# A change to a kernel

A Trainium2 kernel in Tile for eight cores. Each change is traced through the code before it is run; then its result is given, and at the end why.

## The inputs

From the reference program:

~~~python
kernel_name = 'mk_adaln_ffn_d2_seqx_r4_6e4a70'
~~~

The reference program's inputs, by name, type and shape, before any split over the cores:

~~~text
x: bfloat16 [64, 64, 256]
cond_512: bfloat16 [64, 128]
L0_cond_weight: bfloat16 [256, 256]
L0_cond_bias: bfloat16 [256]
L0_cond_affine_w: bfloat16 [256, 128]
L0_cond_affine_b: bfloat16 [256]
L0_ffn_w1: bfloat16 [1024, 256]
L0_ffn_conv_w: bfloat16 [1024, 1, 3]
L0_ffn_conv_b: bfloat16 [1024]
L0_ffn_w2: bfloat16 [256, 1024]
L1_cond_W_dec: bfloat16 [128, 7710]
L1_cond_b_dec: bfloat16 [7710]
L1_cond_V: bfloat16 [30, 256]
L1_ffn_W_fc: bfloat16 [1024, 256]
L1_ffn_ln_w: bfloat16 [1024]
L1_ffn_ln_b: bfloat16 [1024]
L1_ffn_W_proj: bfloat16 [256, 1024]
~~~

## The kernel

This version passes the check below. Lines that stand in the diff are not repeated here, as marked.

~~~python
# ... lines 1 to 3 stand in the diff
from concourse import mybir
from concourse.kernels.custom_comms.operand import get_peer_info
from concourse.libnrt import ArmIdentity, PhysicalAddress
A = mybir.AluOpType
AF = mybir.ActivationFunctionType
DT = mybir.dt
BF, F32, F16, I16 = DT.bfloat16, DT.float32, DT.float16, DT.int16
PSUM = bass.MemoryType.PSUM
POOL, SP = mybir.EngineType.Pool, mybir.EngineType.SP
# ... lines 13 to 19 stand in the diff
        arm = ArmIdentity(k, n=NARMS)
        table[(arm.node_id_4, arm.logical)] = arm.pa
    return table
def kernel(tc: tile.TileContext, ins: dict, outs: list) -> None:
    nc = tc.nc
    out = outs[0]
    v, s, g, pe = nc.vector, nc.scalar, nc.gpsimd, nc.tensor
    ranks = _ranks()
    PE_, ACT, DVE = mybir.EngineType.PE, mybir.EngineType.Activation, mybir.EngineType.DVE
    with (
        tc.tile_pool(name="const", bufs=1) as cp,
        tc.tile_pool(name="work", bufs=2) as wp,
        tc.tile_pool(name="pf", bufs=2, space=PSUM) as pf,
        tc.tile_pool(name="pc", bufs=2, space=PSUM) as pc,
# ... lines 34 to 39 stand in the diff
        def bank(pool, shape, dt=F32):
            per = 512 if dt == F32 else 1024
            n = int(np.prod(shape[1:]))
            assert n <= per
            t = pool.tile([128, per], dt, name=pool.name)[0:shape[0], 0:n]
            if len(shape) == 3:
                t = t.rearrange("p (a b) -> p a b", b=shape[2])
            elif len(shape) == 4:
                t = t.rearrange("p (a b c) -> p a b c", b=shape[2], c=shape[3])
            return t
        aff = T([128, 2, 128], BF, "aff")
# ... lines 51 to 143 stand in the diff
        wsq = T([128, 2, 256], BF, "wsq")
        st = T([128, 2, 8], F32, "st")
        st2 = T([128, 2, 8], BF, "st2")
# ... lines 147 to 173 stand in the diff
                pe.matmul(p[:, oc, :], lhsT=wsq[:, cc, oc * 128:(oc + 1) * 128], rhs=st2[:, cc, :], start=cc == 0, stop=cc == 1)
        dsq = T([128, 2, 8], F32, "dsq")
# ... lines 176 to 228 stand in the diff
            am = wp.tile([128, 2], F32, name="am")
            v.tensor_reduce(am[:], y[:], mybir.AxisListType.X, A.max, apply_absolute_value=True)
            v.tensor_scalar(am[:], am[:], 1.0 / 127, 256.0 / 127, A.mult, A.min)
            v.tensor_scalar(am[:], am[:], 1e-5 / 127, None, A.max)
# ... lines 233 to 255 stand in the diff
        def ffn1(n):
            h, jj = n // 4, n % 4
# ... lines 258 to 264 stand in the diff
                v.tensor_copy(dst, src)
            else:
                s.copy(dst, src)
        def conv(n):
            h, jj = n // 4, n % 4
            p = bank(pc, [128, 2, 256])
            for i in range(2):
                j = 2 * jj + i
                for k in range(3):
                    pe.matmul(p[:, i, :].rearrange("p (b q) -> p b q", q=64), lhsT=diag[:, j, k, :], rhs=hpad[:, j, 4 * h:4 * h + 4, k:k + 64], start=k == 0, stop=k == 2)
            for i in range(2):
                j = 2 * jj + i
                s.activation(hs[h][:, j, :], p[:, i, :], AF.Silu, bias=cbf[:, j:j + 1])
        def htr(n):
            h, jj = n // 4, n % 4
            if jj == 0:
                hT[h] = [bank(ph, [128, 1024], BF) for _ in range(2)]
            for t in range(2):
                for i in range(2):
                    j = 2 * jj + i
                    pe.transpose(hT[h][t][:, j * 128:(j + 1) * 128], hs[h][:, j, t * 128:(t + 1) * 128], ident[:])
        def hmax(n):
            h, jj = n // 4, n % 4
            if jj % 2:
                for t in range(2):
                    v.tensor_reduce(amh[h][:, t, jj // 2:jj // 2 + 1], hT[h][t][:, (jj - 1) * 256:(jj + 1) * 256], mybir.AxisListType.X, A.max, apply_absolute_value=True)
        hq, am2 = {}, {}
        def hquant(h):
            am = wp.tile([128, 2], F32, name="amx")
            v.tensor_tensor(am[:], amh[h][:, :, 0], amh[h][:, :, 1], A.max)
            v.tensor_scalar(am[:], am[:], 1.0 / 127, 1e-5 / 127, A.mult, A.max)
            sc = wp.tile([128, 2], F32, name="sch")
            v.reciprocal(sc[:], am[:])
            am2[h] = am
            for t in range(2):
# ... lines 300 to 350 stand in the diff
            for k in range(30):
                pe.matmul(p[:, k, :], lhsT=wv[:, cc, k, :], rhs=condT[:], start=True, stop=True)
            v.tensor_tensor(U[:, cc, :, 0:30].rearrange("p b k -> p k b"), p, bdec[:, cc, :].unsqueeze(2).to_broadcast([128, 30, 8]), A.add)
        def umat2():
            p = bank(pm, [30, 8])
            pe.matmul(p, lhsT=wdec[:, 7680:7710], rhs=condT[:], start=True, stop=True)
# ... lines 357 to 366 stand in the diff
        x1T = T([128, 2, 4, 128], BF, "x1T")
        zT = T([128, 4, 128], BF, "zT")
        qTs, s2s = {}, {}
        def hqT(t):
            pt = bank(pm, [128, 8, 128], F16)
            for j in range(8):
                pe.transpose(pt[:, j, :], hq[t][:, j * 128:(j + 1) * 128], identh[:])
            qT = wp.tile([128, 8, 128], BF, name="qT")
            v.tensor_scalar(qT[:], pt, -1536.0, 127.0, A.add, A.min)
            qTs[t] = qT
# ... lines 377 to 386 stand in the diff
            pt = bank(pm, [128, 2, 128], BF)
            for cc in range(2):
                pe.transpose(pt[:, cc, :], x1[:, t, cc * 128:(cc + 1) * 128], ident[:])
            v.tensor_copy(x1T[:, :, t, :], pt)
        def zmat(t):
            p = bank(pm, [128, 2, 64])
            for i in range(2):
                for cc in range(2):
                    pe.matmul(p[:, i, :], lhsT=U[:, cc, 2 * t + i, :], rhs=x1T[:, cc, t, i * 64:(i + 1) * 64], start=cc == 0, stop=cc == 1)
            v.tensor_tensor(zT[:, t, :].rearrange("k (b s) -> k b s", s=64), p, u256[:, 2 * t:2 * t + 2].unsqueeze(2).to_broadcast([128, 2, 64]), A.add)
        gt = T([128, 4, 8, 128], BF, "gt")
        g2 = T([128, 4, 8, 128], BF, "g2")
        o = T([128, 4, 256], BF, "o")
        pP, rs, nm = {}, {}, {}
        def fc(t):
            for a in range(2):
# ... lines 403 to 418 stand in the diff
            v.scalar_tensor_tensor(msq[:], nmu[:], nmu[:], lneps[:], A.mult, A.subtract)
            var = wp.tile([128, 1], F32, name="var")
            v.scalar_tensor_tensor(var[:], q, 2.0 ** -10, msq[:], A.mult, A.subtract)
            rstd = wp.tile([128, 1], F32, name="rstd")
            g.tensor_tensor(rstd[:], var[:], mhalf[:], A.pow)
# ... lines 424 to 539 stand in the diff
~~~

## The check

Each version is built for the chip and then run in the instruction-level simulator with its race detector on. The run must end, and the outputs must be finite and agree with the reference within bounds. A version can fail by a data race, a semaphore race, a deadlock, NaN or inf, wrong values, a read of memory that it has not written, or a refusal by the build. The simulator fills memory that was never written with NaN and refuses most reads of bytes that still belong to an earlier tile. Tile gives a tile its slot at its first write; tiles of one tag take their slots in the order in which the code first writes them, while other ready work may be reordered; a deadlock over slots is found when the kernel is built.

## Change 1, to the kernel above

~~~diff
--- before.py
+++ after.py
@@ -1,3 +1,4 @@
+import contextlib
 import numpy as np
 import concourse.bass as bass
 import concourse.tile as tile
@@ -13,7 +14,16 @@
 NARMS = 256
 def input_shard_spec():
     b = ("core_a", "core_b", "hbm")
-    return {"x": (b, None, None), "cond_512": (b, None)}
+    return {
+        "x": (b, None, None),
+        "cond_512": (b, None),
+        "L0_ffn_w1": (b, None),
+        "L0_ffn_w2": (None, b),
+        "L1_ffn_W_fc": (b, None),
+        "L1_ffn_W_proj": (None, b),
+        "L1_ffn_ln_w": (b,),
+        "L1_ffn_ln_b": (b,),
+    }
 def _ranks():
     table = {}
     for k in range(NARMS):
@@ -34,6 +44,7 @@
         tc.tile_pool(name="ph", bufs=2, space=PSUM) as ph,
         tc.tile_pool(name="pm", bufs=2, space=PSUM) as pm,
         tc.manual_schedule(engines={PE_, ACT, DVE, POOL, SP}),
+        contextlib.ExitStack() as es,
     ):
         def T(shape, dt, name):
             return cp.tile(shape, dt, name=name)
@@ -51,93 +62,124 @@
         cond = T([8, 128], BF, "cond")
         wt = T([128, 2, 256], BF, "wt")
         x = T([128, 4, 256], BF, "x")
-        w1 = T([128, 8, 256], BF, "w1")
-        w2 = T([128, 2, 1024], BF, "w2")
-        wfc = T([128, 8, 256], BF, "wfc")
-        wpj = T([128, 2, 1024], BF, "wpj")
+        wsh = [T([128, 256], BF, f"wsh{i}") for i in range(4)]
         wdec = T([128, 7710], BF, "wdec")
         V = T([30, 256], BF, "V")
-        cw = T([128, 24], BF, "cw")
+        cw = T([128, 8, 3], BF, "cw")
         cb = T([128, 8], BF, "cb")
-        lnw = T([128, 8], BF, "lnw")
-        lnb = T([128, 8], BF, "lnb")
+        lnw = T([128, 1], BF, "lnw")
+        lnb = T([128, 1], BF, "lnb")
         affb = T([128, 2], BF, "affb")
         biasB = T([128, 256], BF, "biasB")
         bdec = T([128, 2, 30], BF, "bdec")
         bdec2 = T([30, 1], BF, "bdec2")
-        w1src = ins["L0_ffn_w1"][:, :].rearrange("(p j) c -> p j c", p=128)
-        xsrc = ins["x"][:, :, :].rearrange("b s c -> (b s) c").rearrange("(t p) c -> p t c", p=128)
+        landm = [T([1, 8, n], F32, f"landm{n}") for n in (1, 3)]
+        land1 = T([128, 8, 256], BF, "land1")
+        land2 = T([128, 8, 256], BF, "land2")
+        land3 = T([128, 8, 642], BF, "land3")
+        land = [T([128, 8, 256], BF, f"land{t}") for t in range(4)]
+        junk = T([128, 512], BF, "junk")
+        epsd = T([128, 1], F32, "epsd")
+        cc_ = es.enter_context(tc.collective(
+            replica_groups=[list(range(8))],
+            shared_outs=[l[:] for l in [*landm, land1, land2, land3, *land]], sems=9))
+        nc.sync.dma_start(wsh[0][:], ins["L0_ffn_w1"][:, :])
+        s.dma_start(aff[:], ins["L0_cond_affine_w"][:, :].rearrange("(j p) w -> p j w", p=128))
         nc.sync.dma_start(cond[:], ins["cond_512"][:, :])
-        nc.sync.dma_start(aff[:], ins["L0_cond_affine_w"][:, :].rearrange("(j p) w -> p j w", p=128))
         s.dma_start(wt[:], ins["L0_cond_weight"][:, :].rearrange("(j p) c -> p j c", p=128))
-        nc.sync.dma_start(w1[:, 0:4, :], w1src[:, 0:4, :])
-        s.dma_start(w1[:, 4:8, :], w1src[:, 4:8, :])
-        nc.sync.dma_start(x[:], xsrc)
-        nc.sync.dma_start(w2[:], ins["L0_ffn_w2"][:, :].rearrange("(d p) h -> p d h", p=128))
-        nc.sync.dma_start(wfc[:], ins["L1_ffn_W_fc"][:, :].rearrange("(p j) c -> p j c", p=128))
-        nc.sync.dma_start(wpj[:], ins["L1_ffn_W_proj"][:, :].rearrange("(d p) h -> p d h", p=128))
-        nc.sync.dma_start(wdec[:], ins["L1_cond_W_dec"][:, :])
+        nc.sync.dma_start(x[:], ins["x"][:, :, :].rearrange("b s c -> (b s) c").rearrange("(t p) c -> p t c", p=128))
+        nc.sync.dma_start(wsh[1][:].rearrange("p (d h) -> p d h", d=2), ins["L0_ffn_w2"][:, :].rearrange("(d p) h -> p d h", p=128))
+        nc.sync.dma_start(wsh[2][:], ins["L1_ffn_W_fc"][:, :])
+        nc.sync.dma_start(wsh[3][:].rearrange("p (d h) -> p d h", d=2), ins["L1_ffn_W_proj"][:, :].rearrange("(d p) h -> p d h", p=128))
+        nc.sync.dma_start(wdec[:, 0:3840], ins["L1_cond_W_dec"][:, 0:3840])
+        nc.sync.dma_start(wdec[:, 3840:7710], ins["L1_cond_W_dec"][:, 3840:7710])
         nc.sync.dma_start(V[:], ins["L1_cond_V"][:, :])
         nc.sync.dma_start(bdec[:], ins["L1_cond_b_dec"][0:7680].rearrange("(c p k) -> p c k", p=128, k=30))
         nc.sync.dma_start(bdec2[:], ins["L1_cond_b_dec"][7680:7710].rearrange("(p o) -> p o", o=1))
-        nc.sync.dma_start(lnw[:], ins["L1_ffn_ln_w"][:].rearrange("(p j) -> p j", p=128))
-        nc.sync.dma_start(lnb[:], ins["L1_ffn_ln_b"][:].rearrange("(p j) -> p j", p=128))
+        nc.sync.dma_start(lnw[:], ins["L1_ffn_ln_w"][:].rearrange("(p o) -> p o", o=1))
+        nc.sync.dma_start(lnb[:], ins["L1_ffn_ln_b"][:].rearrange("(p o) -> p o", o=1))
         ident = T([128, 128], BF, "ident")
         identh = T([128, 128], F16, "identh")
         onesf = T([128, 128], F32, "onesf")
-        onesb = T([128, 1], BF, "onesb")
+        onesb = T([128, 128], BF, "onesb")
         mhalf = T([128, 1], F32, "mhalf")
         lneps = T([128, 1], F32, "lneps")
-        epsd = T([128, 1], F32, "epsd")
-        junk = T([128, 2048], BF, "junk")
-        hot = T([8, 512], BF, "hot")
+        hot = T([8, 8, 64], BF, "hot")
         Vp = T([128, 2, 128], BF, "Vp")
         U = T([128, 2, 8, 128], BF, "U")
         u256 = T([128, 8], F32, "u256")
         hpad = T([128, 8, 8, 66], BF, "hpad")
         diag = T([128, 8, 3, 128], BF, "diag")
-        W = T([128, 8, 257], BF, "W")
+        pay = T([128, 642], BF, "pay")
+        v.memset(junk[:], 0.0)
         v.memset(epsd[:], 1e-8)
         g.memset(ident[:], 0.0)
         g.affine_select(out=ident[:], in_=ident[:], compare_op=A.not_equal, fill=1.0, base=0, pattern=[[-1, 128]], channel_multiplier=1)
-        s.activation(junk[:, 0:1], epsd[:], AF.Sqrt)
+        s.activation(junk[0:1, 0:1], epsd[0:1, :], AF.Sqrt)
         g.dma_start(affb[:], ins["L0_cond_affine_b"][:].rearrange("(j p) -> p j", p=128))
-        g.dma_start(cw[:], ins["L0_ffn_conv_w"][:, :, :].rearrange("(p j) o k -> p (j o k)", p=128))
+        g.dma_start(cw[:], ins["L0_ffn_conv_w"][:, :, :].rearrange("(j p) o k -> p j (o k)", p=128))
         g.dma_start(biasB[:], ins["L0_cond_bias"][:].rearrange("(o c) -> o c", o=1).to_broadcast([128, 256]))
-        g.dma_start(cb[:], ins["L0_ffn_conv_b"][:].rearrange("(p j) -> p j", p=128))
-        v.memset(onesf[:], 2.0 ** -18)
+        g.dma_start(cb[:], ins["L0_ffn_conv_b"][:].rearrange("(j p) -> p j", p=128))
+        v.memset(onesf[:], 1.0)
         v.memset(onesb[:], 1.0)
         v.memset(mhalf[:], -0.5)
         v.memset(lneps[:], 1e-5)
         v.memset(hpad[:].rearrange("p j b s -> p (j b) s")[:, :, 0:66:65], 0.0)
         v.memset(Vp[:], 0.0)
-        v.memset(U[:], 0.0)
         v.memset(u256[:], 0.0)
-        v.memset(W[:, :, 256:257], 1.0)
-        g.memset(hot[:], 1.0)
-        g.affine_select(out=hot[:], in_=hot[:], compare_op=A.is_ge, fill=0.0, base=0, pattern=[[1, 512]], channel_multiplier=-64)
-        g.affine_select(out=hot[:], in_=hot[:], compare_op=A.is_ge, fill=0.0, base=63, pattern=[[-1, 512]], channel_multiplier=64)
-        g.affine_select(
-            out=diag[:].rearrange("p j k q -> p (j k) q"), in_=cw[:].unsqueeze(2).to_broadcast([128, 24, 128]),
-            compare_op=A.is_equal, fill=0.0, base=0, pattern=[[0, 24], [-1, 128]], channel_multiplier=1)
-        absacc = T([128, 16], F32, "absacc")
-        def abspart(w, i):
-            s.activation(junk[:, 0:int(np.prod(w.shape[1:]))], w, AF.Abs, accum_out=absacc[:, i:i + 1])
-        def mean(i0, n, name, op, eps):
-            ps = bank(pm, [128, 1])
-            for i in range(n):
-                pe.matmul(ps, lhsT=onesf[:], rhs=absacc[:, i0 + i:i0 + i + 1], start=i == 0, stop=i == n - 1)
-            m = T([128, 1], F32, name + "m")
-            r = T([128, 1], F32, name + "r")
-            v.tensor_scalar(m[:], ps, eps, None, op)
-            v.reciprocal(r[:], m[:])
-            return m, r
-        def quant(eng, dst, w, r, tmp):
-            eng.tensor_scalar(tmp, w, r, None if eng is v else 0.0, A.mult, *(() if eng is v else (A.add,)))
-            if eng is v:
-                eng.tensor_scalar(dst, tmp, -1.0, 1.0, A.max, A.min)
-            else:
-                eng.tensor_scalar(dst, tmp, 1.0, -1.0, A.min, A.max)
+        v.memset(pay[:, 384:385], 1.0)
+        v.memset(pay[:, 641:642], 0.0)
+        def warm(pool, n):
+            p = bank(pool, [128, 512])
+            for _ in range(n):
+                pe.matmul(p, lhsT=junkw[:], rhs=junk[:], start=True, stop=True)
+        junkw = T([128, 128], BF, "junkw")
+        v.memset(junkw[:], 0.0)
+        warm(pc, 4)
+        def diag_part(j0, j1):
+            n = (j1 - j0) * 3
+            g.affine_select(
+                out=diag[:, j0:j1].rearrange("p j k q -> p (j k) q"), in_=cw[:, j0:j1].rearrange("p j k -> p (j k)").unsqueeze(2).to_broadcast([128, n, 128]),
+                compare_op=A.is_equal, fill=0.0, base=0, pattern=[[0, n], [-1, 128]], channel_multiplier=1)
+        absacc = T([128, 4], F32, "absacc")
+        msend = T([128, 4], F32, "msend")
+        ms = T([128, 4], F32, "ms")
+        mr = T([128, 4], F32, "mr")
+        junk2 = T([128, 256], BF, "junk2")
+        def shard_abs(i):
+            s.activation(junk2[:], wsh[i][:], AF.Abs, accum_out=absacc[:, i:i + 1])
+        def send_mean(k):
+            i0, n = ((0, 1), (1, 3))[k]
+            p = bank(pm, [128, n])
+            pe.matmul(p, lhsT=onesf[:], rhs=absacc[:, i0:i0 + n], start=True, stop=True)
+            s.mul(msend[:, i0:i0 + n], p, 2.0 ** -18)
+            cc_.remote_dma_broadcast_einops(landm[k][:], msend[0:1, i0:i0 + n], remote_sem=cc_.sems[k], repeat="R p f -> S p R f")
+            cc_.wait_inc(cc_.sems[k], 16, acquire=[landm[k][:]])
+        def recv_mean(k):
+            i0, n = ((0, 1), (1, 3))[k]
+            p = bank(pm, [128, 8 * n])
+            pe.matmul(p, lhsT=onesf[0:1, :], rhs=landm[k][:].rearrange("p r n -> p (r n)"), start=True, stop=True)
+            v.tensor_reduce(ms[:, i0:i0 + n], p.rearrange("p (r n) -> p n r", n=n), mybir.AxisListType.X, A.add)
+            v.tensor_scalar(ms[:, k:k + 1], ms[:, k:k + 1], 1e-5, None, A.max)
+            if k:
+                v.tensor_scalar(ms[:, 2:4], ms[:, 2:4], 1e-6, None, A.add)
+            v.reciprocal(mr[:, i0:i0 + n], ms[:, i0:i0 + n])
+        qi4 = T([128, 4, 256], I16, "qi4")
+        q4 = T([128, 4, 256], BF, "q4")
+        def shard_quant(i):
+            v.tensor_scalar(qi4[:, i, :], wsh[i][:], mr[:, i:i + 1], None, A.mult)
+            v.tensor_scalar(q4[:, i, :], qi4[:, i, :], -1.0, 1.0, A.max, A.min)
+        def shard_tr(i):
+            p = bank(pm, [128, 2, 128], BF)
+            for d in range(2):
+                pe.transpose(p[:, d, :], q4[:, i, d * 128:(d + 1) * 128], ident[:])
+            return p.rearrange("p d q -> p (d q)")
+        w1s = T([128, 256], BF, "w1s")
+        w2s = T([128, 256], BF, "w2s")
+        fs = T([128, 2, 128], BF, "fs")
+        def share(k, dst, src):
+            cc_.remote_dma_broadcast_einops(dst[:], src[:], remote_sem=cc_.sems[k], repeat="R p f -> S p R f")
+            cc_.wait_inc(cc_.sems[k], 16, acquire=[dst[:]])
         affT = T([128, 2, 128], BF, "affT")
         condT = T([128, 8], BF, "condT")
         wT = T([128, 2, 256], BF, "wT")
@@ -147,27 +189,33 @@
         affbf = T([128, 2], F32, "affbf")
         cbf = T([128, 8], F32, "cbf")
         gain = float(1.0 / np.sqrt(128).astype(np.float32))
+        shard_abs(0)
         p = bank(pm, [128, 8], BF)
         pe.transpose(p, cond[:], ident[0:8, 0:8])
         v.tensor_copy(condT[:], p)
+        v.tensor_copy(hot[:], ident[0:8, 0:8].unsqueeze(2).to_broadcast([8, 8, 64]))
+        v.tensor_copy(identh[:], ident[:])
+        send_mean(0)
+        diag_part(0, 2)
         p = bank(pm, [128, 2, 128], BF)
         for j in range(2):
             pe.transpose(p[:, j, :], aff[:, j, :], ident[:])
         v.tensor_copy(affT[:], p)
-        v.tensor_copy(identh[:], ident[:])
         p2 = bank(pf, [128, 2, 256], BF)
         for cc in range(2):
             for oc in range(2):
                 pe.transpose(p2[:, cc, oc * 128:(oc + 1) * 128], wt[:, oc, cc * 128:(cc + 1) * 128], ident[:])
-        v.tensor_copy(wT[:], p2)
+        s.copy(wT[:], p2)
+        v.tensor_copy(affbf[:], affb[:])
         p = bank(pm, [128, 2, 8])
         for j in range(2):
             pe.matmul(p[:, j, :], lhsT=affT[:, j, :], rhs=condT[:], start=True, stop=True)
-        v.tensor_copy(affbf[:], affb[:])
         for j in range(2):
             v.tensor_scalar(st[:, j, :], p[:, j, :], gain, affbf[:, j:j + 1], A.mult, A.add)
         v.tensor_tensor(st2[:], st[:], st[:], A.mult)
         v.tensor_tensor(wsq[:], wT[:], wT[:], A.mult)
+        recv_mean(0)
+        shard_quant(0)
         p = bank(pm, [128, 2, 8])
         for oc in range(2):
             for cc in range(2):
@@ -176,53 +224,50 @@
         dcoT = T([128, 2, 8], BF, "dcoT")
         dco = T([8, 2, 128], BF, "dco")
         s.activation(dsq[:], p, AF.Sqrt, bias=epsd[:])
-        abspart(w1[:, 0:4, :], 0)
-        abspart(w1[:, 4:8, :], 1)
-        s.activation(junk[:, 0:1], epsd[:], AF.Silu)
+        xmT = T([128, 2, 8, 64], BF, "xmT")
+        def xm_half(h):
+            p = bank(pf, [128, 2, 2, 128], BF)
+            for cc in range(2):
+                for i in range(2):
+                    pe.transpose(p[:, cc, i, :], x[:, 2 * h + i, cc * 128:(cc + 1) * 128], ident[:])
+            for cc in range(2):
+                v.tensor_tensor(xmT[:, cc, 4 * h:4 * h + 4, :], p[:, cc].rearrange("p t (b s) -> p (t b) s", s=64), st[:, cc, 4 * h:4 * h + 4].unsqueeze(2).to_broadcast([128, 4, 64]), A.mult)
+        py, D = [], []
+        def xw_half(h):
+            p = bank(ph, [128, 2, 256])
+            py.append(p)
+            for i in range(2):
+                t = 2 * h + i
+                for cc in range(2):
+                    pe.matmul(p[:, i, :], lhsT=xmT[:, cc, 2 * t:2 * t + 2, :].rearrange("p b s -> p (b s)"), rhs=wT[:, cc, :], start=cc == 0, stop=cc == 1)
+        def d_half(h):
+            p = bank(pc, [128, 2, 256])
+            D.append(p)
+            for i in range(2):
+                t = 2 * h + i
+                pe.matmul(p[:, i, :], lhsT=hot[:].rearrange("b c s -> b (c s)")[:, t * 128:(t + 1) * 128], rhs=dco[:].rearrange("b o c -> b (o c)"), start=True, stop=True)
+        xm_half(0)
         with nc.allow_low_precision(reason="bf16 matmul operand"):
             v.reciprocal(dcoT[:], dsq[:])
         p = bank(pm, [8, 2, 128], BF)
         for oc in range(2):
             pe.transpose(p[:, oc, :], dcoT[:, oc, :], ident[:])
         v.tensor_copy(dco[:], p)
-        xmT = T([128, 2, 8, 64], BF, "xmT")
-        for cc in range(2):
-            p = bank(pf, [128, 4, 128], BF)
-            for t in range(4):
-                pe.transpose(p[:, t, :], x[:, t, cc * 128:(cc + 1) * 128], ident[:])
-            v.tensor_tensor(xmT[:, cc], p.rearrange("p t (b s) -> p (t b) s", s=64), st[:, cc, :].unsqueeze(2).to_broadcast([128, 8, 64]), A.mult)
-        q1i = T([128, 8, 256], I16, "q1i")
-        q1 = T([128, 8, 256], BF, "q1")
-        w1T = T([128, 2, 8, 128], BF, "w1T")
-        m1, r1 = mean(0, 2, "w1", A.max, 1e-5)
-        D = [bank(pc, [128, 2, 256]) for _ in range(2)]
-        for t in range(4):
-            pe.matmul(D[t // 2][:, t % 2, :], lhsT=hot[:, t * 128:(t + 1) * 128], rhs=dco[:].rearrange("b o c -> b (o c)"), start=True, stop=True)
-        Ds = T([128, 4, 256], F32, "Ds")
-        for h in range(2):
-            s.copy(Ds[:, 2 * h:2 * h + 2, :], D[h])
-        py = []
-        for h in range(2):
-            p = bank(ph, [128, 2, 256])
-            py.append(p)
-            for i in range(2):
-                t = 2 * h + i
-                for cc in range(2):
-                    pe.matmul(p[:, i, :], lhsT=xmT[:, cc, 2 * t:2 * t + 2, :].rearrange("p b s -> p (b s)"), rhs=wT[:, cc, :], start=cc == 0, stop=cc == 1)
-        def w1_half(a):
-            quant(v, q1[:, 4 * a:4 * a + 4, :], w1[:, 4 * a:4 * a + 4, :], r1[:], q1i[:, 4 * a:4 * a + 4, :])
-            p = bank(pf, [128, 2, 4, 128], BF)
-            for j in range(4):
-                for cc in range(2):
-                    pe.transpose(p[:, cc, j, :], q1[:, 4 * a + j, cc * 128:(cc + 1) * 128], ident[:])
-            s.copy(w1T[:, :, 4 * a:4 * a + 4, :], p)
+        s.copy(w1s[:], shard_tr(0))
+        share(2, land1, w1s)
+        xw_half(0)
+        d_half(0)
         xq = T([128, 4, 256], BF, "xq")
         xqT = T([128, 2, 4, 128], BF, "xqT")
         ys = {}
+        Ds = T([128, 4, 256], F32, "Ds")
         def y_half(h):
             y = wp.tile([128, 2, 256], F32, name="y")
-            v.tensor_tensor(y[:], py[h], Ds[:, 2 * h:2 * h + 2, :], A.mult)
-            (v if h == 0 else g).tensor_tensor(y[:], y[:], biasB[:].unsqueeze(1).to_broadcast([128, 2, 256]), A.add)
+            s.copy(Ds[:, 2 * h:2 * h + 2, :], D[h])
+            for i in range(2):
+                v.tensor_tensor(y[:, i, :], py[h][:, i, :], Ds[:, 2 * h + i, :], A.mult)
+            for i in range(2):
+                (v if h == 0 else g).tensor_tensor(y[:, i, :], y[:, i, :], biasB[:], A.add)
             ys[h] = y
         def xq_half(h):
             y = ys[h]
@@ -233,23 +278,31 @@
             sc = wp.tile([128, 2], F32, name="sc")
             v.reciprocal(sc[:], am[:])
             sd = wp.tile([128, 2], F32, name="sd")
-            v.tensor_scalar(sd[:], am[:], m1[:], None, A.mult)
+            v.tensor_scalar(sd[:], am[:], ms[:, 0:1], None, A.mult)
             pt = bank(pm, [128, 2, 2, 128], BF)
+            qi = wp.tile([128, 2, 256], I16, name="qi")
+            for i in range(2):
+                v.tensor_scalar(qi[:, i, :], y[:, i, :], sc[:, i:i + 1], 127.0, A.mult, A.min)
             for i in range(2):
                 t = 2 * h + i
-                qi = wp.tile([128, 256], I16, name="qi")
-                v.tensor_scalar(qi[:], y[:, i, :], sc[:, i:i + 1], 127.0, A.mult, A.min)
-                v.tensor_scalar(xq[:, t, :], qi[:], -127.0, sd[:, i:i + 1], A.max, A.mult)
+                v.tensor_scalar(xq[:, t, :], qi[:, i, :], -127.0, sd[:, i:i + 1], A.max, A.mult)
                 for cc in range(2):
                     pe.transpose(pt[:, cc, i, :], xq[:, t, cc * 128:(cc + 1) * 128], ident[:])
             s.copy(xqT[:, :, 2 * h:2 * h + 2, :], pt)
-        w1_half(0)
+        for i in (1, 2, 3):
+            shard_abs(i)
         y_half(0)
+        send_mean(1)
+        diag_part(2, 5)
+        xm_half(1)
+        xw_half(1)
+        d_half(1)
         xq_half(0)
-        w1_half(1)
+        recv_mean(1)
         y_half(1)
+        diag_part(5, 8)
         v.tensor_copy(cbf[:], cb[:])
-        abspart(w2[:], 2)
+        s.activation(junk[0:1, 0:1], epsd[0:1, :], AF.Silu)
         Fp, Cp, hT = {}, {}, {}
         hs = [T([128, 8, 256], BF, f"hs{h}") for h in range(2)]
         amh = [T([128, 2, 4], F32, f"amh{h}") for h in range(2)]
@@ -258,7 +311,7 @@
             p = bank(pf, [128, 2, 256])
             for i in range(2):
                 for cc in range(2):
-                    pe.matmul(p[:, i, :], lhsT=w1T[:, cc, 2 * jj + i, :], rhs=xqT[:, cc, 2 * h:2 * h + 2, :].rearrange("p t q -> p (t q)"), start=cc == 0, stop=cc == 1)
+                    pe.matmul(p[:, i, :], lhsT=land1[:, 2 * jj + i, cc * 128:(cc + 1) * 128], rhs=xqT[:, cc, 2 * h:2 * h + 2, :].rearrange("p t q -> p (t q)"), start=cc == 0, stop=cc == 1)
             dst = hpad[:, 2 * jj:2 * jj + 2, 4 * h:4 * h + 4, 1:65]
             src = p.rearrange("p i (b q) -> p i b q", q=64)
             if h == 0:
@@ -300,51 +353,32 @@
                 q = wp.tile([128, 1024], F16, name=f"hq{t}")
                 v.tensor_scalar(q[:], hT[h][t], sc[:, t:t + 1], 1536.0, A.mult, A.add)
                 hq[2 * h + t] = q
-        q2i = T([128, 2, 1024], I16, "q2i")
-        q2 = T([128, 2, 1024], BF, "q2")
-        w2T = T([128, 8, 256], BF, "w2T")
-        pT = T([128, 8, 256], BF, "pT")
-        fT = T([128, 2, 8, 128], BF, "fT")
-        G = T([128, 1024], BF, "G")
         B = T([128, 256], F32, "B")
         C = T([128, 256], F32, "C")
-        qpi = T([128, 2, 1024], I16, "qpi")
-        qp = T([128, 2, 1024], BF, "qp")
-        qfi = T([128, 8, 256], I16, "qfi")
-        qf = T([128, 8, 256], BF, "qf")
-        def colT(q, dst, jj, eng):
-            qv = q[:].rearrange("r d (p j) -> r d j p", j=8)
-            p = bank(pm, [128, 4, 2, 128], BF)
-            for i in range(4):
-                for d in range(2):
-                    pe.transpose(p[:, i, d, :], qv[:, d, 4 * jj + i, :], ident[:])
-            d_ = dst[:, 4 * jj:4 * jj + 4, :].rearrange("p i (d q) -> p i d q", d=2)
-            if eng is v:
-                v.tensor_copy(d_, p)
-            else:
-                s.copy(d_, p)
-        def fcT(jj, eng):
-            p = bank(pm, [128, 2, 4, 128], BF)
-            for j in range(4):
-                for cc in range(2):
-                    pe.transpose(p[:, cc, j, :], qf[:, 4 * jj + j, cc * 128:(cc + 1) * 128], ident[:])
-            if eng is v:
-                v.tensor_copy(fT[:, :, 4 * jj:4 * jj + 4, :], p)
-            else:
-                s.copy(fT[:, :, 4 * jj:4 * jj + 4, :], p)
-        def vT():
+        def prep_w2():
+            shard_quant(1)
+            s.copy(w2s[:], shard_tr(1))
+            share(3, land2, w2s)
+        def prep_fc():
             p = bank(pm, [128, 2, 30], BF)
             for cc in range(2):
                 pe.transpose(p[:, cc, :], V[:, cc * 128:(cc + 1) * 128], ident[0:30, 0:30])
             v.tensor_copy(Vp[:, :, 0:30], p)
-        def gmat(half, eng):
-            p = bank(pm, [128, 512])
+            shard_quant(2)
+            s.copy(fs[:].rearrange("p d q -> p (d q)"), shard_tr(2))
+            p = bank(pm, [128, 128])
             for cc in range(2):
-                pe.matmul(p, lhsT=Vp[:, cc, :], rhs=fT[:, cc, 4 * half:4 * half + 4, :].rearrange("p j q -> p (j q)"), start=cc == 0, stop=cc == 1)
-            if eng is v:
-                v.tensor_copy(G[:, half * 512:(half + 1) * 512], p)
-            else:
-                s.copy(G[:, half * 512:(half + 1) * 512], p)
+                pe.matmul(p, lhsT=Vp[:, cc, :], rhs=fs[:, cc, :], start=cc == 0, stop=cc == 1)
+            s.copy(pay[:, 0:128], p)
+        lnf = T([128, 2], F32, "lnf")
+        def prep_proj():
+            shard_quant(3)
+            v.tensor_copy(lnf[:, 0:1], lnw[:])
+            v.tensor_copy(lnf[:, 1:2], lnb[:])
+            p = shard_tr(3)
+            v.tensor_scalar(pay[:, 128:384], p, lnf[:, 0:1], None, A.mult)
+            v.tensor_scalar(pay[:, 385:641], p, lnf[:, 1:2], None, A.mult)
+            share(4, land3, pay)
         wv = wdec[:, 0:7680].rearrange("w (c i k) -> w c k i", c=2, k=30)
         def umat(cc):
             p = bank(pm, [128, 30, 8])
@@ -357,10 +391,10 @@
             bd2f = T([30, 1], F32, "bd2f")
             v.tensor_copy(bd2f[:], bdec2[:])
             v.tensor_scalar(u256[0:30, :], p, bd2f[:], None, A.add)
-        def bvec(vec, dst):
+        def bvec(c0, dst):
             p = bank(pm, [128, 256])
             for j in range(8):
-                pe.matmul(p, lhsT=vec[:, j:j + 1].to_broadcast([128, 128]), rhs=pT[:, j, :], start=j == 0, stop=j == 7)
+                pe.matmul(p, lhsT=onesb[:], rhs=land3[:, j, c0:c0 + 256], start=j == 0, stop=j == 7)
             v.tensor_copy(dst[:], p)
         x1 = T([128, 4, 256], BF, "x1")
         x1c = T([128, 4, 256], F32, "x1c")
@@ -377,10 +411,10 @@
         def ffn2(t):
             p = bank(pm, [128, 256])
             for j in range(8):
-                pe.matmul(p, lhsT=qTs[t][:, j, :], rhs=w2T[:, j, :], start=j == 0, stop=j == 7)
+                pe.matmul(p, lhsT=qTs[t][:, j, :], rhs=land2[:, j, :], start=j == 0, stop=j == 7)
             if t % 2 == 0:
                 s2 = wp.tile([128, 2], F32, name="s2")
-                v.tensor_scalar(s2[:], am2[t // 2][:], m2[:], None, A.mult)
+                v.tensor_scalar(s2[:], am2[t // 2][:], ms[:, 1:2], None, A.mult)
                 s2s[t // 2] = s2
             v.scalar_tensor_tensor(x1[:, t, :], p, s2s[t // 2][:, t % 2:t % 2 + 1], x[:, t, :], A.mult, A.add)
         def x1tr(t):
@@ -403,16 +437,16 @@
                 p = bank(pc if a else pf, [128, 4, 128])
                 for i in range(4):
                     j = 4 * a + i
-                    pe.matmul(p[:, i, :], lhsT=G[:, j * 128:(j + 1) * 128], rhs=zT[:, t, :], start=True, stop=True)
+                    pe.matmul(p[:, i, :], lhsT=land3[:, j, 0:128], rhs=zT[:, t, :], start=True, stop=True)
                 s.activation(gt[:, t, 4 * a:4 * a + 4, :], p, AF.Gelu)
                 v.tensor_tensor(g2[:, t, 4 * a:4 * a + 4, :], gt[:, t, 4 * a:4 * a + 4, :], gt[:, t, 4 * a:4 * a + 4, :], A.mult)
         def proj(t):
             p = bank(ph, [128, 272])
             for j in range(8):
-                pe.matmul(p[:, 0:257], lhsT=gt[:, t, j, :], rhs=W[:, j, :], start=j == 0, stop=j == 7)
+                pe.matmul(p[:, 0:257], lhsT=gt[:, t, j, :], rhs=land3[:, j, 128:385], start=j == 0, stop=j == 7)
             q = bank(pm, [128, 1])
             for j in range(8):
-                pe.matmul(q, lhsT=g2[:, t, j, :], rhs=onesb[:], start=j == 0, stop=j == 7)
+                pe.matmul(q, lhsT=g2[:, t, j, :], rhs=onesb[:, 0:1], start=j == 0, stop=j == 7)
             nmu = wp.tile([128, 1], F32, name="nmu")
             v.tensor_scalar(nmu[:], p[:, 256:257], -(2.0 ** -10), None, A.mult)
             msq = wp.tile([128, 1], F32, name="msq")
@@ -424,116 +458,98 @@
             e = wp.tile([128, 256], F32, name="e")
             v.scalar_tensor_tensor(e[:], B[:], nmu[:], p[:, 0:256], A.mult, A.add)
             v.scalar_tensor_tensor(o[:, t, :], e[:], rstd[:], x1c[:, t, :], A.mult, A.add)
-        land = [T([128, 8, 256], BF, f"land{t}") for t in range(4)]
         rows = out[:, :, :].rearrange("b s c -> (b s) c").rearrange("(r t p) c -> p r t c", t=4, p=128)
-        with tc.collective(replica_groups=[list(range(8))], shared_outs=[l[:] for l in land], sems=4) as cc_:
-            def send(t):
-                for arm in tc.SwitchCoreId([POOL], n=NARMS):
-                    r, node = arm.logical % 8, arm.node_id_4
-                    base = arm.logical - r
-                    root = ranks[(node, base)]
-                    if r:
-                        peer = get_peer_info(arm.pa, root)
-                        cc_.remote_dma(land[t][:, r, :], o[:, t, :], remote_sem=cc_.sems[t], pid=peer.peer_pid,
-                                       routing_id=peer.peer_routing_id, dma_engine_mask=peer.peer_dma_mask)
-                    else:
-                        if t == 0:
-                            cc_.wait_entry_barrier(synchronizes=[l[:] for l in land])
-                        inc = sum(get_peer_info(ranks[(node, base + q)], arm.pa).peer_dma_mask.bit_count() for q in range(1, 8))
-                        cc_.wait_inc(cc_.sems[t], inc, acquire=[land[t][:]])
-            def store(t):
-                for arm in tc.SwitchCoreId([SP], n=NARMS):
-                    if arm.logical % 8 == 0:
-                        nc.sync.dma_start(rows[:, 0, t, :], o[:, t, :])
-                        nc.sync.dma_start(rows[:, 1:8, t, :], land[t][:, 1:8, :])
-            ffn1(0)
-            ffn1(1)
-            conv(0)
-            m2, r2 = mean(2, 1, "w2", A.max, 1e-5)
-            quant(g, q2[:], w2[:], r2[:], q2i[:])
-            xq_half(1)
-            ffn1(2)
-            conv(1)
-            htr(0)
-            abspart(wfc[:, 0:4, :], 3)
-            ffn1(3)
-            conv(2)
-            htr(1)
-            hmax(1)
-            abspart(wfc[:, 4:8, :], 4)
-            conv(3)
-            htr(2)
-            ffn1(4)
-            mf, rf = mean(3, 2, "wf", A.add, 1e-6)
-            quant(g, qf[:], wfc[:], rf[:], qfi[:])
-            htr(3)
-            hmax(3)
-            ffn1(5)
-            conv(4)
-            hquant(0)
-            colT(q2, w2T, 0, v)
-            colT(q2, w2T, 1, s)
-            ffn1(6)
-            conv(5)
-            htr(4)
-            hqT(0)
-            abspart(wpj[:, 0, :], 5)
-            ffn1(7)
-            conv(6)
-            htr(5)
-            hmax(5)
-            hqT(1)
-            abspart(wpj[:, 1, :], 6)
-            ffn2(0)
-            conv(7)
-            htr(6)
-            mp, rp = mean(5, 2, "wp", A.add, 1e-6)
-            quant(g, qp[:], wpj[:], rp[:], qpi[:])
-            ffn2(1)
-            htr(7)
-            hmax(7)
-            s.activation(junk[:, 0:1], epsd[:], AF.Gelu)
-            hquant(1)
-            x1tr(0)
-            hqT(2)
-            x1tr(1)
-            umat(0)
-            hqT(3)
-            umat(1)
-            umat2()
-            ffn2(2)
-            ffn2(3)
-            zmat(0)
-            zmat(1)
-            x1tr(2)
-            x1tr(3)
-            vT()
-            fcT(0, v)
-            fcT(1, s)
-            gmat(0, v)
-            gmat(1, s)
-            zmat(2)
-            zmat(3)
-            fc(0)
-            colT(qp, pT, 0, v)
-            colT(qp, pT, 1, v)
-            g.tensor_tensor(W[:, :, 0:256], pT[:], lnw[:].unsqueeze(2).to_broadcast([128, 8, 256]), A.mult)
-            bvec(lnw, B)
-            bvec(lnb, C)
-            for t in range(4):
-                g.tensor_tensor(x1c[:, t, :], x1[:, t, :], C[:], A.add)
-            fc(1)
-            proj(0)
-            send(0)
-            store(0)
-            fc(2)
-            proj(1)
-            send(1)
-            store(1)
-            fc(3)
-            proj(2)
-            send(2)
-            store(2)
-            proj(3)
-            send(3)
-            store(3)
+        def send(t):
+            for arm in tc.SwitchCoreId([POOL], n=NARMS):
+                r, node = arm.logical % 8, arm.node_id_4
+                base = arm.logical - r
+                root = ranks[(node, base)]
+                if r:
+                    peer = get_peer_info(arm.pa, root)
+                    cc_.remote_dma(land[t][:, r, :], o[:, t, :], remote_sem=cc_.sems[5 + t], pid=peer.peer_pid,
+                                   routing_id=peer.peer_routing_id, dma_engine_mask=peer.peer_dma_mask)
+                else:
+                    if t == 0:
+                        cc_.wait_entry_barrier(synchronizes=[l[:] for l in land])
+                    inc = sum(get_peer_info(ranks[(node, base + q)], arm.pa).peer_dma_mask.bit_count() for q in range(1, 8))
+                    cc_.wait_inc(cc_.sems[5 + t], inc, acquire=[land[t][:]])
+        def store(t):
+            for arm in tc.SwitchCoreId([SP], n=NARMS):
+                if arm.logical % 8 == 0:
+                    nc.sync.dma_start(rows[:, 0, t, :], o[:, t, :])
+                    nc.sync.dma_start(rows[:, 1:8, t, :], land[t][:, 1:8, :])
+        umat(0)
+        g.memset(U[:, :, :, 30:128], 0.0)
+        ffn1(0)
+        ffn1(1)
+        conv(0)
+        xq_half(1)
+        prep_w2()
+        ffn1(2)
+        conv(1)
+        htr(0)
+        prep_fc()
+        ffn1(3)
+        conv(2)
+        htr(1)
+        hmax(1)
+        prep_proj()
+        conv(3)
+        htr(2)
+        ffn1(4)
+        htr(3)
+        hmax(3)
+        ffn1(5)
+        conv(4)
+        hquant(0)
+        umat(1)
+        umat2()
+        ffn1(6)
+        conv(5)
+        htr(4)
+        hqT(0)
+        ffn1(7)
+        conv(6)
+        htr(5)
+        hmax(5)
+        hqT(1)
+        ffn2(0)
+        conv(7)
+        htr(6)
+        ffn2(1)
+        htr(7)
+        hmax(7)
+        s.activation(junk[0:1, 0:1], epsd[0:1, :], AF.Gelu)
+        hquant(1)
+        x1tr(0)
+        hqT(2)
+        x1tr(1)
+        hqT(3)
+        zmat(0)
+        zmat(1)
+        ffn2(2)
+        ffn2(3)
+        fc(0)
+        bvec(128, B)
+        bvec(385, C)
+        for t in range(4):
+            g.tensor_tensor(x1c[:, t, :], x1[:, t, :], C[:], A.add)
+        x1tr(2)
+        x1tr(3)
+        fc(1)
+        zmat(2)
+        zmat(3)
+        proj(0)
+        send(0)
+        store(0)
+        fc(2)
+        proj(1)
+        send(1)
+        store(1)
+        fc(3)
+        proj(2)
+        send(2)
+        store(2)
+        proj(3)
+        send(3)
+        store(3)
~~~

### Trace

1. Hunks in order.
 - Spec: six weight tensors become sharded over the eight cores.
 - `es` holds the collective, entered early with `sems=9` and nine shared tiles.
 - Tiles: full weights give way to `wsh[0..3]` [128,256]; `landm` [1,8,1] and [1,8,3], `land1`, `land2` [128,8,256] and `land3` [128,8,642] are new. `cw` and `cb` go to "(j p)".
 - Constants: `onesf` is 1.0, `onesb` and `hot` are reshaped, `pay`, `junkw` and `warm` are new.
 - Helpers: `send_mean`, `recv_mean`, `shard_quant`, `shard_tr`, `share`.
 - Style part: split into `xm_half`, `xw_half`, `d_half`; `y_half` and `xq_half` change.
 - `prep_w2`, `prep_fc`, `prep_proj` replace full-size quantisation. `ffn1`, `ffn2`, `fc`, `proj`, `bvec` read land tiles.
 - `send` uses `sems[5 + t]`; the schedule is reordered.

2. Means. `shard_abs(0)` sums 128x256 values per core. `onesf` sums 128 partitions and `s.mul(..., 2.0 ** -18)` divides by 1024*256, so eight received parts add to the full mean. In `recv_mean(1)`, p is [128,24], viewed "p (r n) -> p n r" with n=3, and reduces into `ms[:, 1:4]`. Column 1 gets max 1e-5, columns 2:4 get add 1e-6, as the old `mean` calls did. For k=0 only column 0 is touched. `mr[:, i]` is thus written before `shard_quant(i)` for i = 0 and 1..3.

3. Does the hidden index stay consistent? The w1 row on rank r is r*128+p, so `land1[c, r, cc*128+q]` holds row r*128+q. `ffn1` output j is channel j*128+p, and `cw`, `cb` now load "(j p)". For w2 the shard is [256,128], loaded as [p,d,h]; each transpose gives [h, d p], so `land2[h, r, c]` is hidden r*128+h. `ffn2` contracts `qTs[t][:, j, :]` with `land2[:, j, :]`; `hq` columns are j*128+p. The second block agrees too: fc rows, `lnw` [128,1] and proj columns all use r*128+p. This assumes rank order equals shard order, which `rows`, indexed by `arm.logical % 8`, also relies on.

4. Is every column of `pay` written? 0:128 by `s.copy` in `prep_fc`, 128:384 and 385:641 in `prep_proj`, 384 and 641 by memsets. That is all 642. `proj` reads 128:385, which is 257 columns ending in the ones column. `bvec(128, B)` and `bvec(385, C)` read 256 each. Summing ternary times lnw with `onesb` equals the former lnw-weighted sum. `fc` reads 0:128, the former G block.

5. Does each core's own slot of a land tile arrive? `repeat="R p f -> S p R f"` names eight sources, and the wait is 16. Sixteen divides as two per sender over eight senders and does not divide by seven, so the own slot counts. The body of that call is not printed.

6. Semaphores. Means use 0 and 1; w1, w2 and the payload use 2, 3, 4; outputs use 5..8. Nine exist, and each is waited on once per core. The Trainium skill's DMA page warns that two transfers sharing one semaphore can satisfy a wait early; here all senders of one semaphore belong to one exchange and the wait asks for the whole total, so no partial fill passes.

7. Can Pool's blocking waits close a cycle? Pool order, after `ident` and Pool's four DMAs: mean 0, `diag_part(0, 2)`, share 2, mean 1, diag 2:5, the `y_half(1)` add, diag 5:8, the U memset, share 3, share 4, the x1c adds, then for each t the pow of `proj` and `send`. Share 2 needs `w1s`, from PE and ACT after `recv_mean(0)`, whose wait is earlier on Pool. Share 3 needs `w2s`, whose ACT copy follows `conv(0)`; conv needs diag, already issued on Pool. Share 4 needs `pay`, behind `recv_mean(1)`, whose mean is earlier. All cores run the same order, so no core holds back an exchange another needs first.

8. PSUM slots. pc: warm takes slot 0, D0 slot 1, D1 slot 0, `conv(0)` slot 1 after `s.copy` reads D0. ph: py0 and py1 fill both; `hT[0]` waits for `y_half(1)`, which precedes `htr(0)` in code. `hT[1]` starts in `htr(4)`, after `hquant(0)`. `proj(0)` comes after `hquant(1)`. pm tiles are each consumed before the second next tile is first written: in `xq_half`, `pt` is first written at the transposes, and no other pm tile lies between. Two slots per pool suffice throughout.

9. Does dropping `v.memset(U[:], 0.0)` leave NaN? `g.memset(U[:, :, :, 30:128], 0.0)` covers the tail, and `umat(0)` and `umat(1)` write 0:30 for both cc before `zmat(0)`. `u256` rows 30:128 keep their memset. `Vp` is cleared before `prep_fc` fills 0:30.

10. `hot` is `ident[0:8, 0:8]` broadcast over 64, giving hot[b, c, s] = (b == c); flattened it is the former 8x512 selector. `xm_half` writes `xmT[:, cc, 4h:4h+4, :]`, the range `xw_half(h)` reads. `warm` reads `junk` and `junkw` after their memsets; its bank is never read.

11. Operand rules. Pool ops touch SBUF only, among them diag, U, y, biasB, x1c. PSUM inputs go to `s.mul`, `s.copy`, `s.activation` and DVE with one PSUM tensor each, as in `y_half`, where D is copied to `Ds` first. The PSUM page requires this, since a second PSUM input reads as zeros. The mean matmuls are fp32, K=128 and K=1, within a bank. In SBUF many 4 KiB tiles vanish and about 22 KiB of land tiles arrive, so space shrinks.

12. Are sent sources overwritten? `msend` column 0 and columns 1:4 are disjoint; `w1s`, `w2s` and `pay` are each filled for one share. Land tiles are written by no local compute instruction, so an early peer meets no local compute write. The explicit `wait_entry_barrier` now stands in the root arm after five broadcasts. Whether a second barrier wait is harmless is decided by code not printed; a level already reached would pass again.

13. Schedule tail. `fc(0)` follows `zmat(0)`; `fc(1)` follows `zmat(1)`; `zmat(2)` follows `x1tr(2)`; the x1c loop follows `ffn2(3)` and `bvec(385, C)`. Every read has its writer earlier.

14. No printed line yields a fault, so a pass is expected. The riskiest new access is the read of `land3` by `fc` and `proj`; `cc_.wait_inc(cc_.sems[k], 16, acquire=[dst[:]])` closes it. The remaining doubt is the late entry barrier at the root and the broadcast count of 16 for a four-byte payload.

Verdict before the run: it passes the check (chance of passing: 70 in 100).

### Result

The version deadlocked.

~~~text
concourse.bass_interp.DeadlockException: Deadlock detected!
Tile land1_138 (needed by I-144, InstRemoteDMABroadcastHostgenTriggerAnt from kernel.py::83) is waiting for a slot of tag 'land1' (without tag= or offset=, a tile's tag is its name) of pool 'const' (bufs=1); all of that tag's slots are held by land1_134.
Tile land2_139 (needed by I-144, InstRemoteDMABroadcastHostgenTriggerAnt from kernel.py::83) is waiting for a slot of tag 'land2' (without tag= or offset=, a tile's tag is its name) of pool 'const' (bufs=1); all of that tag's slots are held by land2_135.
Tile land3_140 (needed by I-144, InstRemoteDMABroadcastHostgenTriggerAnt from kernel.py::83) is waiting for a slot of tag 'land3' (without tag= or offset=, a tile's tag is its name) of pool 'const' (bufs=1); all of that tag's slots are held by land3_136.
If the tiles on a line above must be live at the same time, raise bufs= for their tag or give some of them another tag.
Core 0, ins I-145, InstRegisterAlu from kernel.py::83 deadlocked waiting for instruction I-144, InstRemoteDMABroadcastHostgenTriggerAnt from kernel.py::83 to start in instruction I-145
Core 0, ins I-176, InstMemset from kernel.py::116 deadlocked waiting for instruction I-145, InstRegisterAlu from kernel.py::83 to start in instruction I-176
Core 0, ins I-179, InstRegisterMove from kernel.py::117 deadlocked waiting for instruction I-176, InstMemset from kernel.py::116 to start in instruction I-179
Core 0, ins I-177, InstTensorScalarAffineSelect from kernel.py::117 deadlocked waiting for instruction I-176, InstMemset from kernel.py::116 to complete in instruction I-177
Core 0, ins I-177, InstTensorScalarAffineSelect from kernel.py::117 deadlocked waiting for instruction I-179, InstRegisterMove from kernel.py::117 to start in instruction I-177
Core 0, ins I-181, InstDMACopy from kernel.py::119 deadlocked waiting for instruction I-177, InstTensorScalarAffineSelect from kernel.py::117 to start in instruction I-181
[cut]
~~~

## Trying a fix

The message says that land1_138, land2_139 and land3_140, all needed by I-144, wait for tags of pool 'const' (bufs=1) whose slots land1_134, land2_135 and land3_136 hold. The helper `T` passes `name` on to `cp.tile`, and the name is the tag. Change 1 adds tiles named "land1", "land2" and "land3" for weights and payload, while `f"land{t}"` for t = 1, 2, 3 names the output tiles alike; land0 stands alone. Both sets stand in `shared_outs`, so I-144 at line 83, likely the signal that opens the collective, needs all at once, while the first set stays live until `ffn1`, `ffn2` and `proj`. The Core 0 lines, cut at the end, only follow I-144. Seven tags are needed. Renaming the list's tiles mends all three pairs in one line; `bufs=2` would double the pool. "landm1" and "landm3" collide with nothing printed.

~~~diff
--- before.py
+++ after.py
@@ -78,5 +78,5 @@
         land2 = T([128, 8, 256], BF, "land2")
         land3 = T([128, 8, 642], BF, "land3")
-        land = [T([128, 8, 256], BF, f"land{t}") for t in range(4)]
+        land = [T([128, 8, 256], BF, f"landout{t}") for t in range(4)]
         junk = T([128, 512], BF, "junk")
         epsd = T([128, 1], F32, "epsd")
~~~

With landout0 to landout3 every shared tile has its own slot, so I-144 can start. The three split tags add 12 KiB per partition at most, and the new land tiles total about 34 KiB beside constants that shrank, so space should hold. The root's explicit `wait_entry_barrier` after five broadcasts was never reached by a run and remains the main doubt, with numeric slips in the sharded means and weights behind it. Chance of passing: 70 in 100.

The patched version passed the check.

The run confirms that the repeated names were the fault and that the late entry barrier passes; the patched version was not run on a chip. The patch cures the fault for the check and gives up nothing of the change but up to 12 KiB per partition. Renaming the three literals would do too. "the new land tiles total about 34 KiB" counts the four output tiles, which stood before; about 18 KiB is new. Line 83 is printed: it is `cc_ = es.enter_context(tc.collective(`. That I-144 is the signal that opens the collective was a guess at the body of that call, which is not printed.

## Why change 1 failed

The deciding rule is in the message: "without tag= or offset=, a tile's tag is its name". The helper `T` gives neither `tag=` nor `offset=`, and its pool is opened with `bufs=1`, so each name owns exactly one slot, and an instruction that needs two tiles of one name can never start. Before the change no other printed tile bore a name that `f"land{t}"` produces, which kept each output tile in a slot of its own.

On a chip. The build stops while the instructions are being ordered, so no program exists and nothing reaches a chip.

The trace in hindsight. Step 8 concerns the PSUM pools, and its "Two slots per pool suffice throughout" says nothing of the pool "const", which has one slot per tag and was not examined. Step 1 listed `land1`, `land2` and `land3` as new without setting them beside `f"land{t}"`; writing out that comprehension would have shown the collision. Step 14's "No printed line yields a fault" falls with it.

Step 7 treated the waits as blocking Pool. As called, `wait_inc` only declares a count; this core's later accesses to the `acquire=` buffers wait for it. Step 6's "each is waited on once per core" is also wrong for semaphores 5 to 8: `send` calls `wait_inc` only in the arm where `r` is 0.

Step 11's "about 22 KiB" is wrong: 4096 + 4096 + 10272 bytes is about 18 KiB per partition, plus the small `landm`.

Step 5's 16 is right: each of eight senders adds 2. The late entry barrier doubted in steps 12 and 14 stands unchanged in the patched version, which passed.

To carry over. When a change adds named tiles to a `bufs=1` pool, expand every f-string name in that pool and compare it with the new literal names. Without `tag=`, `offset=` or a `bufs=` of their own, two tiles of such a pool in SBUF or PSUM that share a name share one slot, and one instruction needing both can never start.
